# A change to a kernel

A Trainium2 kernel in raw Bass. Each change is traced through the code before it is run; then its result is given, and at the end why.

## The inputs

From the reference program:

~~~python
kernel_name = 'mk_gnn_resnorm_d4_gnn_r32_d0b686'
~~~

The reference program's inputs, by name, type and shape:

~~~text
x: float32 [3125, 256]
src: int32 [50000]
dst: int32 [50000]
edge_attr_3: float32 [50000, 3]
edge_weight: float32 [50000]
L0_gnn_weight: float32 [512, 256]
L0_gnn_bias: float32 [256]
L1_gnn_W: float32 [256, 256]
L1_gnn_a_src: float32 [8, 32]
L1_gnn_a_dst: float32 [8, 32]
L1_gnn_edge_W: float32 [256, 3]
L1_gnn_edge_b: float32 [256]
L1_gnn_bias: float32 [256]
L2_gnn_W_gcn: float32 [256, 64]
L2_gnn_b_gcn: float32 [64]
L2_gnn_g0: float32 [64]
L2_gnn_beta0: float32 [64]
L2_gnn_W1: float32 [64, 256]
L2_gnn_a_src1: float32 [4, 64]
L2_gnn_a_dst1: float32 [4, 64]
L2_gnn_b1: float32 [256]
L2_gnn_g1: float32 [256]
L2_gnn_beta1: float32 [256]
L2_gnn_W2: float32 [256, 256]
L2_gnn_a_src2: float32 [4, 64]
L2_gnn_a_dst2: float32 [4, 64]
L2_gnn_b2: float32 [256]
L2_gnn_g2: float32 [256]
L2_gnn_beta2: float32 [256]
L3_gnn_l0_w1: float32 [256, 256]
L3_gnn_l0_b1: float32 [256]
L3_gnn_l0_g1: float32 [256]
L3_gnn_l0_be1: float32 [256]
L3_gnn_l0_w2: float32 [256, 256]
L3_gnn_l0_b2: float32 [256]
L3_gnn_l0_g2: float32 [256]
L3_gnn_l0_be2: float32 [256]
L3_gnn_l1_w1: float32 [256, 256]
L3_gnn_l1_b1: float32 [256]
L3_gnn_l1_g1: float32 [256]
L3_gnn_l1_be1: float32 [256]
L3_gnn_l1_w2: float32 [256, 256]
L3_gnn_l1_b2: float32 [256]
L3_gnn_l1_g2: float32 [256]
L3_gnn_l1_be2: float32 [256]
L3_gnn_l2_w1: float32 [256, 256]
L3_gnn_l2_b1: float32 [256]
L3_gnn_l2_g1: float32 [256]
L3_gnn_l2_be1: float32 [256]
L3_gnn_l2_w2: float32 [256, 256]
L3_gnn_l2_b2: float32 [256]
~~~

## The kernel

This version passes the check below. Parts that the changes do not touch are left out, as marked.

~~~python
from contextlib import ExitStack
import concourse.bass as bass
from concourse import mybir
P = 128
N = 3125
NT = 25
NP = NT * P
E = 50000
ET = 392
EB, EQ = 4, 98
S = ET + NT - 1
SB, SQ = 4, 104
UN, HU = 16, 8
AU = 32
# ... lines 15 to 18 left out
CARRY = NC * CW - ET + 1
# ... lines 20 to 22 left out
HOLD, GRP = 8, 5
# ... lines 24 to 29 left out
GW = 272
# ... lines 31 to 38 left out
QU = 4
AK = 2 * 32 + 3 * 4
# ... lines 41 to 49 left out
AX = mybir.AxisListType
# ... lines 51 to 55 left out
def build(nc, a):
    with ExitStack() as ctx:
        def sb(name, shape, dt=F32):
            return ctx.enter_context(nc.sbuf_tensor(name, shape, dt))
        def sem(name):
            return ctx.enter_context(nc.semaphore(name))
        def dram(name, shape, dt=F32):
            return nc.dram_tensor(name, shape, dt).ap()
# ... lines 64 to 72 left out
        alpha = score_sb[:, NT * GW:NT * GW + S * 8].rearrange("p (s h) -> p s h", s=S)
# ... lines 74 to 92 left out
        iota_p = sb("iota_p", [P, 1])
        iota_m = sb("iota_m", [P, 1])
        ident = sb("ident", [P, P])
        before = sb("before", [P, P])
        ones = sb("ones", [P, P])
# ... lines 98 to 116 left out
        flat_s = shared_sb[:, 0:UN * GW]
        flat_o = onehot[:, :, :].rearrange("p u w -> p (u w)")
        attr_c = flat_s[0:AK, 0:QU * P].bitcast(BF16).rearrange("p (h k e) -> p h k e", h=2, k=QU)
        lo_hot = flat_s[:, 512:512 + UN * NT].rearrange("p (u t) -> p u t", u=UN)
        MIX1, MIX2 = NT + D // 8 + 1, NT + 3
        mixed1 = shared_sb[:, 6656:6656 + 2 * QU * 8 * MIX1].rearrange("p (r u h w) -> p r u h w", r=2, u=QU, h=8)
# ... lines 123 to 129 stand in the diff
        flat_h = score_sb[:, 0:NT * GW]
        wide = flat_a[:, 16 * GW:16 * GW + UN * P].bitcast(BF16).rearrange("p (q n e) -> p q n e", q=UN // QU, n=2)
        src_b = flat_a[:, 0:152].bitcast(BF16)[:, 0:3 * 4 * NT].rearrange("p (m h t) -> p m h t", m=3, h=4)
# ... lines 133 to 154 left out
        hot_t0 = flat_o[:, 0:1024].rearrange("p (h e) -> p h e", h=2)
# ... lines 156 to 179 left out
        ring = {"gcn": shared_sb[:, 0:HOLD * GRP * CW // 2].bitcast(BF16).rearrange("p (r c w) -> p r c w", r=HOLD, c=GRP),
# ... lines 181 to 196 left out
        ps = ctx.enter_context(nc.psum_tensor("ps", [P, 8, 512], F32))
        table = [dram(f"table{k}", (NP, D)) for k in range(3)]
        t_adj = dram("t_adj", (ACELLS, 1), BF16)
        t_key = dram("t_key", (S, P))
# ... lines 201 to 212 stand in the diff
        step_mm = sem("step_mm")
        step_acc = sem("step_acc")
        w_ready = sem("w_ready")
        dv = sem("dv")
        moved = [sem(f"moved{k}") for k in range(NACC)]
        attr_in = [sem(f"attr_in{h}") for h in range(2)]
        key_in = [sem(f"key_in{h}") for h in range(2)]
        adj_in = [sem(f"adj_in{r}") for r in range(HOLD)]
        adj_used = sem("adj_used")
        def runs(end, *names):
            return [(n + end, c) for n, c in names]
        def by_layer(name, *counts):
            return [(f"{name}{k}", c) for k, c in enumerate(counts)]
        turns = [(n, NT) for n in ("x2", "gcnt", "gatt1", "gatt2", "l2r", "x3", "gint0", "gint1")]
        dense = ("gcn", "gin0", "gin1", "gin2")
        parts = [(f"{c}{n}", 1 if c else (5 if n == "gcn" else NT)) for n in dense for c in ("", "c")]
        products = [(n, NT) for n in ("gcn", "gat1", "gat2", "gin_last")]
        gin = [(n, 2 * len(NODE_CHUNKS)) for n in ("gin_mm1_0", "gin_mm2_0", "gin_mm1_1", "gin_mm2_1", "gin_mm1_2")]
        norms = [(n, 1) for n in ("gcn", "gat1", "gat2", "gin0a", "gin0b", "gin1a", "gin1b", "gin2a")]
        rooted = [("ln0", NG)] + [(n, 1) for n in ("deg", "ln1", "bn_gcn", "bn_gat1", "bn_gat2", "ln2", "bn_gin0a", "bn_gin0b",
                                   "bn_gin1a", "bn_gin1b", "bn_gin2a", "ln3")]
        shared = [runs("_tp", *turns), runs("_ev", *turns), runs("_mm", *products), runs("_ev", *products),
                  gin, runs("_ev", *gin), [("var_" + n, c) for n, c in rooted], [("std_" + n, c) for n, c in rooted],
                  [("bnsc_" + n, c) for n, c in norms],
                  by_layer("al_t", 8, 4, 4), by_layer("scan_f", 8, 4, 4), by_layer("scan_r", 8, 4, 4), by_layer("peak_t", 8, 4, 4),
                  by_layer("peak_ev", 8, 4, 4), by_layer("ends", 2, 2, 2), by_layer("carried", 2, 2, 2), by_layer("carry_t", 2, 2, 2),
                  by_layer("segs_done", 1, 1, 1), by_layer("lrelu", 1, 1, 1), by_layer("alpha_sub", 1, 1, 1), by_layer("exp", 1, 1, 1),
                  by_layer("scores", 1, 1, 1), by_layer("ln", NG, 1, 1, 1), by_layer("gin_z", 1, 1, 1), by_layer("gin_h", 1, 1),
                  [(f"elu_neg{k}", 2) for k in (1, 2)], [(f"elu_exp{k}", 2) for k in (1, 2)],
                  [(f"{n}{k}", 1) for k in (1, 2) for n in ("gat_in", "self_sub", "gat_out")] + [("elu2", 1)],
                  [("self_w1", 1), ("self_w2", 1)],
# ... lines 244 to 249 stand in the diff
            base, signal = 0, sem("s_" + group[0][0])
            for name, n in group:
                stage[name] = (signal, base)
                base += n
        def done(name):
            if name not in stage:
                stage[name] = (sem("s_" + name), 0)
            return stage[name][0]
        def count(name, n):
            return done(name), stage[name][1] + n
        block = ctx.enter_context(nc.Block())
        IDX = {n: i for i, n in enumerate(ROWS)}
        COL = {n: i for i, n in enumerate(COLS)}
# ... lines 263 to 273 left out
        turn_at = {k: n for n, k in enumerate(turn_order)}
        product_at = {k: n for n, k in enumerate(product_order)}
# ... lines 276 to 287 left out
        def _(sp):
# ... lines 289 to 297 left out
            first = NP - CARRY
# ... lines 299 to 317 left out
            put(t_attr.rearrange("(b q) e -> q b e", b=SB), attr_b.rearrange("p b m e -> p b (m e)"), done("attr_out"))
# ... lines 319 to 323 left out
            def on_each(t, first, n):
                return t[bass.ds(first, n), :].rearrange("s e -> (s e)").unsqueeze(0).to_broadcast([P, n * P])
            sp.wait_ge(*count("key_out", 32))
            with sp.Fori(0, L0IT) as i:
                for q in range(L0N):
                    k, h = L0N * i + q, q % 2
                    sp.wait_ge(*count("key_used", k + 1))
                    sp.sem_inc(done("sp_go"), 1)
                    sp.dma_start(wide_key[:, h, :], on_each(t_key, i * L0U + q * L0H, L0H)).then_inc(key_in[h], 16)
                    sp.wait_ge(*count("l0_hot", k + 1))
                    sp.wait_ge(*count("l0_eq", k + 1))
                    sp.sem_inc(done("sp_go"), 1)
                    sp.dma_start(wide0[:, h, :], on_each(t_drel, i * L0U + q * L0H, L0H)).then_inc(wide0_in[h], 16)
                    sp.dma_start(wide_src[:, h, :], on_each(t_src, i * L0U + q * L0H, L0H)).then_inc(src_in[h], 16)
# ... lines 338 to 340 left out
            for g in range(NG):
# ... lines 342 to 346 left out
                for k in range(NACC):
                    into = flat_a[:, g * GRP * D:(g + 1) * GRP * D] if k == 0 else group_in[g][:, k - 1, :]
                    put(into.rearrange("p (t d) -> p t d", t=GRP), t_neigh[k][g * GRP * P:(g + 1) * GRP * P, :].rearrange("(t p) d -> p t d", p=P),
# ... lines 350 to 372 stand in the diff
                    at = lap * NC * GRP + j
                    if at >= HOLD:
                        sp.wait_ge(adj_used, at - HOLD + 1)
# ... lines 376 to 383 left out
            ring_in("gcn", 0, 0, NC * GRP)
            score_rows(1)
            sp.wait_ge(*count("gcn_mm", NT))
            put(weights[:, 2:4, 0:D], a["L2_gnn_W2"].rearrange("(c p) n -> p c n", p=P), done("ld_gat2"))
            score_rows(2)
            for l in range(3):
# ... lines 390 to 396 left out
                put(weights[:, 0:2, 0:D], a[f"L3_gnn_l{l}_w1"].rearrange("(c p) n -> p c n", p=P), done(f"ld_gin{l}"))
                put(weights[:, 2:4, 0:D], a[f"L3_gnn_l{l}_w2"].rearrange("(c p) n -> p c n", p=P), done(f"ld_gin{l}"))
# ... lines 399 to 405 left out
        def _(pool):
# ... lines 407 to 410 left out
            pool.iota(iota_p[:, :], [[0, 1]], 0, 1, allow_small_or_imprecise_dtypes=True).then_inc(done("iota"), 1)
            pool.memset(ones[:, :], 1.0).then_inc(done("iota"), 1)
            pool.wait_ge(*count("te", 1))
            for b in range(SB):
                at = bass.IndirectOffsetOnAxis(ap=te_i[:, b:b + 1], axis=0)
                pool.indirect_dma_start(key_i[:, b, :], None, a["dst2"], at).then_inc(done("key_rows"), 16)
                pool.indirect_dma_start(srow_i[:, b, :], None, a["src2"], at).then_inc(done("src_rows"), 16)
# ... lines 418 to 424 stand in the diff
                for u in range(L0H):
                    if not first:
                        pool.wait_ge(moved[u], 16 * k)
                    pool.sem_inc(done("l0_prev" if u == L0H - 1 else "pool_go"), 1)
                    pool.indirect_dma_start(t_neigh[u], bass.IndirectOffsetOnAxis(ap=idx_b[:, q * L0H + u:q * L0H + u + 1], axis=0),
                                            msg[:, q * L0H + u, :], None, compute_op=ALU.add).then_inc(moved[u], 16)
            pool.sem_inc(done("l0_prev"), 3)
            pool.wait_ge(*count("zero_tab", 16 * NACC * (NT + 1)))
            l0_scatter(0, 0, first=True)
            with pool.Fori(0, L0IT - 1) as i:
                for q in range(1, L0N + 1):
                    l0_scatter(L0N * i + q, q % L0N)
            for q in range(1, L0N):
                l0_scatter(L0N * (L0IT - 1) + q, q)
# ... lines 439 to 452 stand in the diff
                pool.wait_ge(*count("dst_mm", 3))
                pool.sem_inc(done("pool_go"), 1)
                for j in range(EDGES_T):
                    if j >= NACC:
                        pool.wait_ge(moved[j % NACC], 16 * (L0K + j // NACC))
                    pool.indirect_dma_start(t_adj, bass.IndirectOffsetOnAxis(ap=adj_x[:, j:j + 1], axis=0), counts[:, j:j + 1],
                                            None).then_inc(moved[j % NACC], 16)
            def carry_ends(name, ready):
                pool.wait_ge(*ready)
                for i, n in enumerate(SEQ):
                    if i >= 2:
                        pool.wait_ge(*count("agg_mm_" + name, i - 1))
                    pool.sem_inc(done("pool_go"), 1)
                    for k in range(CT):
                        last = pool.tensor_scalar(ends_at[:, i % 2, k, :], iota[:, :], carry_d[:, n, k:k + 1], None, ALU.is_equal)
# ... lines 468 to 473 stand in the diff
                        pool.wait_ge(idx_ready, (S // HU) * g + 4 * i + h + 1)
                        pool.sem_inc(done("pool_go"), 1)
                        for c in (2 * h, 2 * h + 1):
# ... lines 477 to 482 left out
                            pool.sem_inc(done("pool_go"), 1)
                            for u in range(c * GU, c * GU + GU):
                                pool.indirect_dma_start(slots[:, u, 0:w], None, tab, bass.IndirectOffsetOnAxis(ap=idx_a[:, u:u + 1], axis=0)
                                                        ).then_inc(gath[c] if c < NACC else moved[c - NACC], 16)
            adjacency()
# ... lines 488 to 494 stand in the diff
        @block.tensor
        def _(pe):
            pe.sem_inc(step_mm, AU)
            pe.sem_inc(done("l0_pre"), 2)
            pe.sem_inc(done("enc_free"), 2)
            pe.sem_inc(done("src_mm"), 2)
            pe.sem_inc(done("dst_mm"), 2)
            pe.sem_inc(done("l0_x"), 2)
            tn_regs = [pe.alloc_register(f"pe_tn{u}") for u in range(UN)]
            def tiles_of(first, n):
                pe.load(tn_regs[0:n], tn_i[0:1, bass.ds(first, n)])
# ... lines 506 to 516 left out
            for b in range(EB):
                mm = pe.matmul(ps[:, 0, 0:S], ones[0:EQ, :], mask_t[:, b, :], start=(b == 0), stop=(b == EB - 1))
            for o in range(SB):
                for b in range(EB):
                    mm = pe.matmul(ps[0:SQ, 1, o:o + 1], mask_t[:, b, o * SQ:(o + 1) * SQ], ones[0:EQ, 0:1],
# ... lines 522 to 578 left out
            def first_layer_nodes():
# ... lines 580 to 585 left out
                for g in range(NG + 2):
                    if g < NG:
                        now = range(GRP * g, GRP * g + GRP)
# ... lines 589 to 594 left out
                    if g >= 2:
                        now = range(GRP * (g - 2), GRP * (g - 2) + GRP)
# ... lines 597 to 600 left out
                        for t in now:
# ... lines 602 to 609 left out
            def node_rows(name, chunks, p, w, wait, n):
                pe.wait_ge(*count(wait, n))
                for t in range(NT):
                    if t >= 4:
                        pe.wait_ge(*count(name + "_ev", t - 3))
                    for j, c in enumerate(chunks):
# ... lines 616 to 619 left out
            def look_up(k, H):
                pe.wait_ge(*count(f"scores{k}", 1))
                ahead = 2 if k == 0 else 1
                with pe.Fori(0, S // UN) as i:
                    at = tiles_of(i * UN, UN)
                    for q in range(UN // QU):
                        n = 4 * (S // UN) * k + 4 * i + q
                        if k == 0:
                            pe.wait_ge(attr_in[q % 2], 48 * (2 * i + q // 2 + 1))
                            pe.wait_ge(*count("enc_done", 4 * i + q + 2))
                            for j in range(QU):
# ... lines 631 to 637 stand in the diff
                            if k == 0:
# ... lines 639 to 651 stand in the diff
                                mm = pe.matmul(ps[:, 2 + q % 2, 24 * j:24 * j + 24], hot, dst_b[:, bass.ds(at[q * QU + j], 1), :, :],
                                               start=True, stop=True)
                        mm.then_inc(done("dst_mm"), 1)
                pe.wait_ge(*count("dst_used", 4 * (S // UN) * (k + 1) + 2))
            def max_segments(k, H):
                pe.wait_ge(*count(f"lrelu{k}", 1))
                for h in range(H):
                    if h >= 4:
                        pe.wait_ge(*count(f"scan_f{k}", h - 3))
                    for b in range(SB):
                        mm = pe.transpose(ps[0:SQ, h % 4, b * P:(b + 1) * P], alpha[:, b * SQ:(b + 1) * SQ, h], ident[:, :])
# ... lines 663 to 680 left out
            def add_up(g, w):
                with pe.Fori(0, S // AU) as i:
# ... lines 683 to 791 left out
            for l in range(3):
# ... lines 793 to 800 left out
                pe.wait_ge(*count(f"ld_gin{l}", 32))
                def gin_mm(name, w0, src):
                    n = 0
                    for n0, w in NODE_CHUNKS:
                        for m in range(DC):
                            if n >= 4:
                                pe.wait_ge(*count(name + "_ev", n - 3))
                            for c in range(DC):
                                mm = pe.matmul(ps[:, 4 + n % 4, 0:w], weights[:, w0 + c, m * P:(m + 1) * P], src[:, c, n0:n0 + w],
# ... lines 810 to 818 left out
                else:
                    node_rows("gin_last", (2, 3), P, D, f"gin_z{l}", 1)
        @block.scalar
# ... lines 822 to 827 stand in the diff
                act.wait_ge(key_in[h], 8 * (k - h) + 16)
                act.wait_ge(*count("key_eq", k + 1))
                for j in range(L0H):
                    last = act.activation(key_gap[:, j * P:(j + 1) * P], wide_key[:, h, j * P:(j + 1) * P], ACT.Abs,
                                          bias=adj_nf[:, bass.ds(i * L0U + q * L0H + j, 1)])
# ... lines 833 to 835 left out
                act.activation(key_eq[:, h, :], key_gap, ACT.Relu, bias=ones[:, 0:1], scale=-1.0).then_inc(done("key_eq"), 1)
                act.wait_ge(*count("l0_pre", k + 3))
                act.wait_ge(*count("l0_prev", k + 1))
                act.activation(msg[:, q * L0H:q * L0H + L0H, :].rearrange("p u d -> p (u d)"),
                               ps[:, 4 + 2 * h:6 + 2 * h, :].rearrange("p b d -> p (b d)"), ACT.Copy).then_inc(done("l0_evac"), 1)
            act.sem_inc(done("key_eq"), 1)
# ... lines 842 to 844 left out
            with act.Fori(0, NT) as i:
                act.dma_start(by_source[:, :, bass.ds(i, 1), :].rearrange("p n c w -> p n (c w)"), nothing).then_inc(done("adj_zero"), 16)
# ... lines 847 to 850 left out
            def turned(name, n_tiles, p, c, dst, bank=0):
                for t in range(n_tiles):
                    act.wait_ge(*count(name + "_tp", t + 1))
                    act.activation(dst[0:p, 0:c, t * P:(t + 1) * P], ps[0:p, bank + t % 4, 0:c * P].rearrange("p (c n) -> p c n", c=c),
                                   ACT.Copy).then_inc(done(name + "_ev"), 1)
# ... lines 856 to 859 left out
            def rows_out(name, w, scale=None):
                for t in range(NT):
                    act.wait_ge(*count(name + "_mm", t + 1))
                    act.activation(hrows[:, t, 0:w], ps[:, 4 + t % 4, 0:w], ACT.Copy,
                                   scale=1.0 if scale is None else scale(t)).then_inc(done(name + "_ev"), 1)
            def encoded():
                with act.Fori(0, S // UN) as i:
                    for q in range(UN // QU):
                        n = 4 * i + q
# ... lines 869 to 874 stand in the diff
                        act.wait_ge(*count("dst_used", 4 * i + q + 1))
# ... lines 876 to 890 stand in the diff
            def first_indices(g):
                for h in range(AU // HU):
                    index(g, 0, h)
            def indices(g):
                with act.Fori(1, S // AU) as i:
                    for h in range(AU // HU):
                        index(g, i, h)
            def split(name, n, src, p0, rest, p1, ready):
                for t in range(n + 1):
                    if t < n:
                        act.wait_ge(*ready(t))
                        act.activation(p0(t), src(t), ACT.Copy).then_inc(done("p0_" + name), 1)
                    if t > 0:
                        act.wait_ge(*count("rest_" + name, t))
                        act.activation(p1(t - 1), rest(t - 1), ACT.Copy).then_inc(done("p1_" + name), 1)
            def weights_of(k, H):
                for h in range(H):
                    act.wait_ge(*count(f"peak_t{k}", h + 1))
                    act.activation(peak[:, :, h], ps[:, h % 4, 0:S], ACT.Copy).then_inc(done(f"peak_ev{k}"), 1)
                act.wait_ge(*count(f"alpha_sub{k}", 1))
                act.activation(alpha[:, :, 0:H], alpha[:, :, 0:H], ACT.Exp).then_inc(done(f"exp{k}"), 1)
            def turned_tile(kind, t, dst):
                n = turn_at[kind, t]
                act.wait_ge(*count("node_turn", n + 1))
                act.activation(dst, ps[:, n % 4, 0:D].rearrange("p (c n) -> p c n", c=DC), ACT.Copy).then_inc(done("node_turn_ev"), 1)
            def first_layer_nodes():
                for g in range(NG + 2):
# ... lines 918 to 920 left out
                    if 1 <= g <= NG:
                        now = slice(GRP * (g - 1), GRP * g)
                        act.wait_ge(*count("var_ln0", g))
                        act.activation(small[:, now, 1], small[:, now, 0], ACT.Sqrt).then_inc(done("std_ln0"), 1)
                    if g >= 2:
                        now = range(GRP * (g - 2), GRP * (g - 2) + GRP)
# ... lines 927 to 930 left out
                        for t in now:
                            turned_tile("l1", t, cols[:, :, t * P:(t + 1) * P])
                        for t in now:
                            n = product_at["l1", t]
                            act.wait_ge(*count("node_mm", n + 1))
                            act.activation(hrows[:, t, 0:GW], ps[:, 4 + n % 4, 0:GW], ACT.Copy).then_inc(done("l1_ev"), 1)
# ... lines 937 to 949 left out
            rows_out("gcn", 64, lambda t: deg[:, t, 1:2])
            five = lambda g: slice(GRP * g, GRP * g + GRP)
            split("gcn", 5, lambda g: hrows[:, five(g), 0:64], lambda g: h_gcn[:, five(g), 0, :], lambda g: rest_gcn[:, five(g), :],
# ... lines 953 to 958 left out
            act.activation(cols[0:64, 0, :], cols[0:64, 0, :], ACT.Identity, bias=bnsc[0:64, 0, 1:2],
                           scale=bnsc[0:64, 0, 0:1]).then_inc(done("gat_in1"), 1)
# ... lines 961 to 967 stand in the diff
                act.wait_ge(*count(f"self_sub{k}", 1))
                act.activation(small[:, :, 0:4], small[:, :, 0:4], ACT.Exp).then_inc(done(f"self_w{k}"), 1)
# ... lines 970 to 975 left out
            def biased(name, dst, bias):
                n = 0
                for n0, w in NODE_CHUNKS:
                    for m in range(DC):
                        act.wait_ge(*count(name, n + 1))
                        act.activation(dst[:, m, n0:n0 + w], ps[:, 4 + n % 4, 0:w], ACT.Identity,
                                       bias=vec(bias, m)).then_inc(done(name + "_ev"), 1)
                        n += 1
            def relu_scaled(name, buf, ready):
                act.wait_ge(*count("bnsc_" + name, 1))
                for c in range(DC):
                    last = act.activation(buf[:, c, :], buf[:, c, :], ACT.Relu, bias=bnsc[:, c, 1:2], scale=bnsc[:, c, 0:1])
                last.then_inc(done(ready), 1)
            for l in range(3):
# ... lines 990 to 995 left out
                act.activation(c_gin[:, :, :], ps[:, 0:2, :], ACT.Copy).then_inc(done(f"carry_ev_gin{l}"), 1)
# ... lines 997 to 1008 left out
        def _(dve):
# ... lines 1010 to 1014 left out
            dve.sem_inc(step_acc, RING)
            for name, n in (("src_used", 2), ("dst_used", 2), ("l0_eq", 2), ("l0_msg", 2), ("l0_hot", 2), ("key_used", 2), ("counted", 2)):
                dve.sem_inc(done(name), n)
# ... lines 1018 to 1115 left out
            dve.tensor_scalar(trash_p, iota_p[:, :], float(TRASH), None, ALU.add).then_inc(done("pre"), 1)
            dve.wait_ge(*count("pre", 1))
            def l0_hot(k, h):
                dve.wait_ge(wide0_in[h], 8 * (k - h) + 16)
                dve.wait_ge(*count("l0_x", k + 1))
                dve.tensor_scalar(hot_t0[:, h, :], wide0[:, h, :], iota_p[:, :], None, ALU.is_equal).then_inc(done("l0_hot"), 1)
            def l0_quarter(k, q, last=False):
                h = q % 2
                half = slice(h * L0H, h * L0H + L0H)
                now = bass.ds(k * L0H, L0H)
# ... lines 1126 to 1129 left out
                dve.tensor_tensor(eq[:, half, :], wide_src[:, h, :].rearrange("p (u e) -> p u e", u=L0H),
                                  src_xf[:, now].unsqueeze(2).to_broadcast([P, L0H, P]), ALU.is_equal).then_inc(done("l0_eq"), 1)
# ... lines 1132 to 1141 left out
                dve.tensor_reduce(cnt, v, AX.X, ALU.add).then_inc(done("l0_dv"), 1)
                dve.tensor_scalar(l0d, src_xf[:, now], -1.0, trash_p, ALU.mult, ALU.add).then_inc(done("l0_dv"), 1)
# ... lines 1144 to 1147 left out
                dve.tensor_tensor(idx_b[:, q * L0H:q * L0H + L0H], l0m, src_xf[:, now], ALU.add).then_inc(done("l0_sidx"), 1)
                dve.wait_ge(*count("key_eq", k + 2))
                dve.tensor_reduce(counted_f[:, now], key_eq[:, h, :].rearrange("p (u e) -> p u e", u=L0H), AX.X, ALU.add).then_inc(done("counted"), 1)
# ... lines 1151 to 1172 left out
            def fold(k, H, p, chunks, src_row, dst_row, loaded):
# ... lines 1174 to 1178 left out
                for j, r in enumerate((src_row, dst_row)):
                    link(dve.tensor_tensor(folded[0:p, 0:n, :], w[:, :, 0:D], row(r)[0:p, :].unsqueeze(1).to_broadcast([p, n, D]), ALU.mult))
                    last = dve.tensor_reduce(w[:, :, D + 8 * j:D + 8 * j + H], folded[0:p, 0:n, :].rearrange("p c (h d) -> p c h d", h=H),
                                             AX.X, ALU.add)
# ... lines 1183 to 1185 left out
            def node_scores(k, H, name):
# ... lines 1187 to 1189 left out
                else:
# ... lines 1191 to 1193 left out
                    dve.tensor_copy(src_b[:, 0, :, :], src)
                    link(dve.tensor_copy(dst_b[:, :, 0, :], node_s[:, :, 8:16]))
                    dve.tensor_tensor(src_r, src, src_b[:, 0, :, :], ALU.subtract)
                    link(dve.tensor_tensor(dst_r, node_s[:, :, 8:16], dst_b[:, :, 0, :], ALU.subtract))
                    dve.tensor_copy(src_b[:, 1, :, :], src_r)
                    link(dve.tensor_copy(dst_b[:, :, 1, :], dst_r))
                    dve.tensor_tensor(src_b[:, 2, :, :], src_r, src_b[:, 1, :, :], ALU.subtract)
                    dve.tensor_tensor(dst_b[:, :, 2, :], dst_r, dst_b[:, :, 1, :], ALU.subtract).then_inc(done(f"scores{k}"), 1)
            def edge_scores(k, H):
# ... lines 1203 to 1208 stand in the diff
                    dve.wait_ge(*count("sc_dv", first + per * i + 1))
                    for q in range(quarters):
                        n = 4 * (S // UN) * k + 4 * i + q
                        now = bass.ds(i * UN + q * QU, QU)
                        hot = lo_hot[:, q * QU:(q + 1) * QU, :].unsqueeze(2).to_broadcast([P, QU, H, NT])
                        mix1, mix2 = mixed1[:, q % 2], mixed2[:, q % 2]
                        if q >= 2:
                            dve.wait_ge(*count("sc_dv", first + per * i + q))
                        dve.wait_ge(*count("src_mm", n + 3))
                        if k == 0:
                            for b in range(2):
                                last = dve.tensor_tensor(mix1[:, 2 * b:2 * b + 2, :, 0:NT],
                                                         ps[:, b, 0:2 * NT * H].rearrange("p (u h t) -> p u h t", u=2, h=H),
                                                         hot[:, 2 * b:2 * b + 2], ALU.mult)
                            last.then_inc(done("src_used"), 1)
                            dve.wait_ge(*count("enc_done", 4 * i + q + 3))
                            dve.wait_ge(*count("dst_mm", n + 3))
                            dve.tensor_copy(mix1[:, :, :, NT + 32:NT + 33], ps[:, 4:8, D + 8:D + 16].unsqueeze(3))
                            last = dve.tensor_tensor(mix1[:, :, :, NT:NT + 32], enc[:, q * QU:q * QU + QU, :].rearrange("p u (h d) -> p u h d", h=8),
                                                     ps[:, 4:8, 0:D].rearrange("p u (h d) -> p u h d", h=8), ALU.mult)
                            last.then_inc(done("dst_used"), 1)
                            dve.wait_ge(*count("src_used", n + 3))
                            dve.wait_ge(*count("dst_used", n + 3))
                            dve.tensor_reduce(alpha[:, now, :], mix1, AX.X, ALU.add).then_inc(done("sc_dv"), 1)
                        else:
                            dve.tensor_tensor(mix2[:, :, :, 0:NT], ps[:, q % 2, 0:QU * NT * H].rearrange("p (u h t) -> p u h t", u=QU, h=H),
# ... lines 1235 to 1245 stand in the diff
                dve.scalar_tensor_tensor(al, al, 0.2, al, ALU.mult, ALU.max).then_inc(done(f"lrelu{k}"), 1)
                dve.wait_ge(*count(f"lrelu{k}", 1))
                for h in range(H):
# ... lines 1249 to 1287 left out
            def add_up(g, w, H):
                columns = ps[:, 7, 0:P]
                link(dve.tensor_copy(columns, iota[:, 0:P]))
                def prepare(i, h):
                    half, pair = slice(h * HU, h * HU + HU), slice(h % 2 * HU, h % 2 * HU + HU)
                    now = bass.ds(i * AU + h * HU, HU)
# ... lines 1294 to 1299 left out
                    dve.tensor_tensor(onehot[:, pair, :], columns.unsqueeze(1).to_broadcast([P, HU, P]),
                                      drel[:, now].unsqueeze(2).to_broadcast([P, HU, P]), ALU.is_equal).then_inc(oh_ready, 1)
# ... lines 1302 to 1353 left out
            def first_layer_nodes():
# ... lines 1355 to 1366 left out
                def spread(g):
                    now = range(GRP * g, GRP * g + GRP)
# ... lines 1369 to 1371 left out
                    for t in now:
                        last = dve.bn_stats(stats[:, t, 0:6], resid[:, t, :])
                    link(last)
                    for t in now:
                        last = dve.bn_aggr(mv[:, t, :], stats[:, t, 0:6])
                    link(last)
                    now = slice(GRP * g, GRP * g + GRP)
                    dve.tensor_scalar(small[:, now, 0], mv[:, now, 1], LN_EPS, None, ALU.add).then_inc(done("var_ln0"), 1)
                def centred(g):
                    now = slice(GRP * g, GRP * g + GRP)
                    dve.wait_ge(*count("std_ln0", g + 1))
                    link(dve.reciprocal(small[:, now, 2], small[:, now, 1]))
                    dve.scalar_tensor_tensor(small[:, now, 3], mv[:, now, 0], -1.0, small[:, now, 2], ALU.mult, ALU.mult).then_inc(done("ln0"), 1)
# ... lines 1385 to 1387 left out
                dve.memset(attr_c[:, :, :, :], 0.0).then_inc(done("attr_clear"), 1)
# ... lines 1389 to 1400 left out
                        centred(g - 2)
            first_layer_nodes()
# ... lines 1403 to 1408 stand in the diff
            link(dve.reciprocal(small[:, :, :], small[:, :, :]))
            acc4 = accum[:, :, 0:D].rearrange("p t (h d) -> p t h d", h=8)
# ... lines 1411 to 1414 left out
            dve.sem_inc(done("var_deg"), 1)
# ... lines 1416 to 1419 left out
            split("gcn", 5, lambda g: hrows[:, five(g), 0:64], lambda g: h_gcn[:, five(g), 0, :], lambda g: rest_gcn[:, five(g), :],
                  lambda g: h_gcn[:, five(g), 1, :], lambda g: h_gcn[:, five(g), 2, :])
            dve.wait_ge(adj_used, GRP)
            dve.tensor_reduce(c_gcn, ps[:, 0:4, 0:192].rearrange("p v (m d) -> p v d m", m=3), AX.X, ALU.add).then_inc(done("carry_ev_gcn"), 1)
# ... lines 1424 to 1426 left out
            for i, n in enumerate(SEQ):
                dve.wait_ge(*count("agg_mm_gcn", i + 1))
                w = 1 if i == 0 else 4
                last = dve.tensor_reduce(accum[:, 4 * n:4 * n + w, 0:64],
                                         ps[:, 4 * (i % 2):4 * (i % 2) + w, 0:192].rearrange("p v (m d) -> p v d m", m=3), AX.X, ALU.add)
# ... lines 1432 to 1443 left out
            for k in (1, 2):
# ... lines 1445 to 1456 left out
                dve.sem_inc(done(f"self_sub{k}"), 1)
# ... lines 1458 to 1477 left out
                dve.sem_inc(done("gat_in2" if k == 1 else "elu2"), 1)
# ... lines 1479 to 1551 left out
~~~

## The check

Each version is built for the chip and then run in the instruction-level simulator with its race detector on. The run must end, and the outputs must be finite and agree with the reference within bounds. A version can fail by a data race, a semaphore race, a deadlock, NaN or inf, wrong values, a read of memory that it has not written, or a refusal by the build. The simulator fills memory that was never written with NaN and refuses most reads of bytes that still belong to an earlier tile.

## Change 1, to the kernel above

~~~diff
--- before.py
+++ after.py
@@ -123,7 +123,8 @@
         mixed2 = shared_sb[:, 6656:6656 + 2 * QU * 4 * MIX2].rearrange("p (r u h w) -> p r u h w", r=2, u=QU, h=4)
         apart = flat_s[:, 3072:3072 + 2 * QU * P].rearrange("p (h e) -> p h e", h=2)
         hot_t = flat_o.rearrange("p (h n e) -> p h n e", h=2, n=2)
-        hot_b = flat_o[:, 0:2 * QU * P].bitcast(BF16).rearrange("p (h n e) -> p h n e", h=2, n=2)
+        hot_b = flat_o[:, :].bitcast(BF16).rearrange("p (q n e) -> p q n e", q=UN // QU, n=2)
+        hot_k = flat_s[:, 1024:1024 + 2 * QU * P].bitcast(BF16).rearrange("p (h n e) -> p h n e", h=2, n=2)
         enc = accum[:, 0:16, 0:D]
         segs = accum[0:SQ, :, :].rearrange("p t w -> p (t w)")[:, 0:8 * SB * P].rearrange("p (h b e) -> p h b e", h=8, b=SB)
         flat_a = accum[:, :, :].rearrange("p t w -> p (t w)")
@@ -201,12 +202,14 @@
         t_hi = dram("t_hi", (S, P), BF16)
         t_drel = dram("t_drel", (S, P), BF16)
         t_src = dram("t_src", (S, P))
+        t_hot = dram("t_hot", (S // QU, P, 2 * QU * P), BF16)
         t_neigh = [dram(f"t_neigh{k}", (NP + P, D)) for k in range(NACC)]
         t_attr = dram("t_attr", (S, 12 * P), BF16)
         gath = [sem(f"gath{c}") for c in range(NACC)]
         wide_in = [sem(f"wide_in{q}") for q in range(UN // QU)]
         src_in = [sem(f"src_in{h}") for h in range(2)]
         wide0_in = [sem(f"wide0_in{h}") for h in range(2)]
+        hot_kept = [sem(f"hot_kept{h}") for h in range(2)]
         idx_ready = sem("idx_ready")
         msg_ready = sem("msg_ready")
         oh_ready = sem("oh_ready")
@@ -244,6 +247,7 @@
                   [("p0_" + n, c) for n, c in parts], [("rest_" + n, c) for n, c in parts],
                   [("p1_" + n, c) for n, c in parts], [("split_" + n, c) for n, c in parts],
                   [("carry_ev_" + n, 1) for n in dense], [("carry_tp_" + n, 1) for n in dense[1:]],
+                  [("ld_" + n, 16) for n in ("w0", "w1", "gcn", "gat1")], [("ld_gat2", 16)] + by_layer("ld_gin", 32, 32, 32),
                   [("ends_" + n, NC) for n in dense], [("agg_mm_" + n, NC) for n in dense], [("agg_ev_" + n, NC) for n in dense]]
         stage = {}
         for group in shared:
@@ -350,23 +354,41 @@
                         done(f"ld_neigh{g % 2}"))
             def score_rows(k):
                 sp.wait_ge(*(count("node_mm", product_at["l0", NT - 1] + 1), count("gcnt_ev", NT), count("gat_in2", 1))[k])
-                with sp.Fori(0, S // UN) as i:
+                if k == 1:
+                    for h in range(2):
+                        sp.wait_ge(hot_kept[h], 16 * (S // QU // 2) + 16)
+                if k > 0:
+                    with sp.Fori(0, S // UN) as i:
+                        for q in range(UN // QU):
+                            sp.wait_ge(*count("dst_mm", 4 * (S // UN) * k + 4 * i + q - 1))
+                            sp.sem_inc(done("sp_go"), 1)
+                            sp.dma_start(hot_b[:, q, :, :].rearrange("p n e -> p (n e)"),
+                                         t_hot[bass.ds(4 * i + q, 1), :, :].rearrange("a p e -> p (a e)")).then_inc(wide_in[q], 16)
+                    return
+                def keep(i, q):
+                    sp.wait_ge(*count("hot_k", 4 * i + q + 2))
+                    sp.sem_inc(done("sp_go"), 1)
+                    sp.dma_start(t_hot[bass.ds(4 * i + q, 1), :, :].rearrange("a p e -> p (a e)"),
+                                 hot_k[:, q % 2, :, :].rearrange("p n e -> p (n e)")).then_inc(hot_kept[q % 2], 16)
+                def fetch(i, q):
+                    sp.wait_ge(*count("hot_s", 4 * i + q + 1))
+                    sp.sem_inc(done("sp_go"), 1)
+                    for j, t in enumerate((t_hi, t_drel)):
+                        sp.dma_start(wide[:, q, j, :], on_each(t, i * UN + q * QU, QU)).then_inc(wide_in[q], 16)
+                    sp.wait_ge(*count("attr_clear", 1))
+                    sp.wait_ge(*count("enc_free", 4 * i + q + 1))
+                    for b in range(3):
+                        sp.dma_start(attr_c[32 * b:32 * b + 12, q % 2, :, :],
+                                     t_attr.rearrange("s (r e) -> r s e", r=12)[:, bass.ds(i * UN + q * QU, QU), :]
+                                     ).then_inc(attr_in[q % 2], 16)
+                for q in range(UN // QU):
+                    fetch(0, q)
+                with sp.Fori(1, S // UN) as i:
                     for q in range(UN // QU):
-                        n = 4 * (S // UN) * k + 4 * i + q
-                        sp.wait_ge(*count("hot_s", n + 1))
-                        sp.sem_inc(done("sp_go"), 1)
-                        if k > 0:
-                            sp.wait_ge(*count("hot_t", n - S // QU + 1))
-                            sp.sem_inc(done("sp_go"), 1)
-                        for j, t in enumerate((t_hi, t_drel)):
-                            sp.dma_start(wide[:, q, j, :], on_each(t, i * UN + q * QU, QU)).then_inc(wide_in[q], 16)
-                        if k == 0:
-                            sp.wait_ge(*count("attr_clear", 1))
-                            sp.wait_ge(*count("enc_free", 4 * i + q + 1))
-                            for b in range(3):
-                                sp.dma_start(attr_c[32 * b:32 * b + 12, q % 2, :, :],
-                                             t_attr.rearrange("s (r e) -> r s e", r=12)[:, bass.ds(i * UN + q * QU, QU), :]
-                                             ).then_inc(attr_in[q % 2], 16)
+                        keep(i - 1, q)
+                        fetch(i, q)
+                for q in range(UN // QU):
+                    keep(S // UN - 1, q)
             adj_view = t_adj.rearrange("(n p g w) o -> n g p (w o)", n=NC, p=P, g=NT // GRP)
             def ring_in(into, lap, first, last):
                 for j in range(first, last):
@@ -418,7 +440,6 @@
                 pool.indirect_dma_start(ew_g[:, b, :], None, a["ew2"], at).then_inc(done("ew_rows"), 16)
                 pool.indirect_dma_start(attr_g[:, b, :], None, a["attr"], at).then_inc(done("attr_rows"), 16)
             pool.sem_inc(done("hot_s"), UN // QU)
-            pool.sem_inc(done("hot_t"), UN // QU)
             def l0_scatter(k, q, first=False):
                 pool.wait_ge(*count("l0_evac", k + 3))
                 pool.wait_ge(*count("l0_sidx", k + 1))
@@ -439,14 +460,6 @@
             for u in range(L0H):
                 pool.wait_ge(moved[u], 16 * L0K)
             pool.sem_inc(done("l0_scat_all"), 1)
-            def one_hots(k):
-                with pool.Fori(0, S // UN) as i:
-                    for q in range(UN // QU):
-                        n = 4 * (S // UN) * k + 4 * i + q
-                        pool.wait_ge(wide_in[q], 32 * ((S // UN) * k + i + 1))
-                        pool.wait_ge(*count("dst_mm", n + 1))
-                        pool.sem_inc(done("pool_go"), 1)
-                        pool.tensor_scalar(hot_b[:, q % 2, 1, :], wide[:, q, 1, :], iota_p[:, :], None, ALU.is_equal).then_inc(done("hot_t"), 1)
             def adjacency():
                 pool.wait_ge(*count("adj_zero", 16 * NT))
                 pool.wait_ge(*count("counts", 1))
@@ -468,6 +481,9 @@
                     last.then_inc(done("ends_" + name), 1)
             def gathers(g, tab, w, ready, n):
                 pool.wait_ge(*count(ready, n))
+                if g == 0:
+                    for h in range(2):
+                        pool.wait_ge(hot_kept[h], 16 * (S // QU // 2) + 16)
                 pool.wait_ge(*count("sc_dv", (UN // QU + 1) * (S // UN) * (g + 1)))
                 with pool.Fori(0, S // AU) as i:
                     for h in range(AU // HU):
@@ -488,7 +504,6 @@
             gathers(0, table[0], D, "table0", 16)
             carry_ends("gcn", (step_mm, AU + S))
             for k in (1, 2):
-                one_hots(k)
                 gathers(k, table[k], D, f"table{k}", 16)
             for l in range(3):
                 carry_ends(f"gin{l}", (step_mm, AU + 3 * S) if l == 0 else count(f"agg_mm_gin{l - 1}", NC))
@@ -631,7 +646,10 @@
                                 mm = pe.matmul(ps[:, 2 + j // 2, (j % 2) * D:(j % 2) * D + D], attr_c[:, q % 2, j, :], attr_wb[:, :],
                                                start=True, stop=True)
                             mm.then_inc(done("enc_free"), 1)
-                        pe.wait_ge(*count("hot_s", n + 1 + UN // QU))
+                        if k == 0:
+                            pe.wait_ge(*count("hot_s", n + 1 + UN // QU))
+                        else:
+                            pe.wait_ge(wide_in[q], 32 * (S // UN) + 16 * ((S // UN) * (k - 1) + i + 1))
                         pe.wait_ge(*count("src_used", n + ahead))
                         for j in range(QU):
                             out = ps[:, j // 2, (j % 2) * NT * H:(j % 2 + 1) * NT * H] if k == 0 else ps[:, q % 2, j * NT * H:(j + 1) * NT * H]
@@ -639,13 +657,13 @@
                                 mm = pe.matmul(out, hot_t[:, q % 2, 0, j * P:(j + 1) * P], src_ht[:, :, :], start=True, stop=True)
                                 continue
                             for m in range(3):
-                                mm = pe.matmul(out, hot_b[:, q % 2, 0, j * P:(j + 1) * P], src_b[:, m, :, :], start=(m == 0), stop=(m == 2))
+                                mm = pe.matmul(out, hot_b[:, q, 0, j * P:(j + 1) * P], src_b[:, m, :, :], start=(m == 0), stop=(m == 2))
                         mm.then_inc(done("src_mm"), 1)
+                        pe.wait_ge(*count("dst_used", n + ahead))
                         if k > 0:
-                            pe.wait_ge(*count("hot_t", n - S // QU + 1 + UN // QU))
-                        pe.wait_ge(*count("dst_used", n + ahead))
+                            pe.wait_ge(*count("dst_copied", n - S // QU + 1))
                         for j in range(QU):
-                            hot = (hot_t if k == 0 else hot_b)[:, q % 2, 1, j * P:(j + 1) * P]
+                            hot = hot_t[:, q % 2, 1, j * P:(j + 1) * P] if k == 0 else hot_b[:, q, 1, j * P:(j + 1) * P]
                             if k == 0:
                                 mm = pe.matmul(ps[:, 4 + j, 0:GW], hot, hrows[:, bass.ds(at[q * QU + j], 1), :], start=True, stop=True)
                             else:
@@ -822,6 +840,10 @@
         def _(act):
             act.sem_inc(done("l0_evac"), 2)
             act.sem_inc(done("enc_done"), 2)
+            act.sem_inc(done("hot_k"), 1)
+            act.sem_inc(done("dst_copied"), 2)
+            for h in range(2):
+                act.sem_inc(hot_kept[h], 16)
             act.wait_ge(*count("pre", 1))
             def l0_evac(i, q):
                 k, h = L0N * i + q, q % 2
@@ -869,6 +891,7 @@
                         act.wait_ge(wide_in[q], 32 * (i + 1))
                         act.wait_ge(*count("dst_mm", n + 1))
                         act.wait_ge(*count("hot_s", n + UN // QU))
+                        act.wait_ge(*count("hot_k", n + 1))
                         act.activation(apart[:, :, :], wide[:, q, :, :], ACT.Abs, bias=iota_m[:, :]).then_inc(done("apart"), 1)
                         act.wait_ge(*count("apart", n + 1))
                         act.activation(hot_t[:, q % 2, :, :], apart[:, :, :], ACT.Relu, bias=ones[:, 0:1], scale=-1.0).then_inc(done("hot_s"), 1)
@@ -876,15 +899,18 @@
                         act.wait_ge(*count("enc_free", 4 * i + q + 3))
                         act.activation(enc[:, q * QU:q * QU + QU, :], ps[:, 2:4, :].rearrange("p b (j d) -> p (b j) d", j=2),
                                        ACT.Relu).then_inc(done("enc_done"), 1)
-            def src_one_hots(k):
+                        act.wait_ge(hot_kept[q % 2], 8 * (4 * i + q - q % 2) + 16)
+                        act.activation(hot_k[:, q % 2, :, :], apart[:, :, :], ACT.Relu, bias=ones[:, 0:1], scale=-1.0).then_inc(done("hot_k"), 1)
+            def dst_copies(k):
+                first = (UN // QU + 1) * (S // UN) * k
                 with act.Fori(0, S // UN) as i:
                     for q in range(UN // QU):
                         n = 4 * (S // UN) * k + 4 * i + q
-                        act.wait_ge(wide_in[q], 32 * ((S // UN) * k + i + 1))
-                        act.wait_ge(*count("src_mm", n + 1))
-                        act.activation(apart[:, q % 2, :], wide[:, q, 0, :], ACT.Abs, bias=iota_m[:, :]).then_inc(done("apart"), 1)
-                        act.wait_ge(*count("apart", 4 * (S // UN) * k + 4 * i + q + 1))
-                        act.activation(hot_b[:, q % 2, 0, :], apart[:, q % 2, :], ACT.Relu, bias=ones[:, 0:1], scale=-1.0).then_inc(done("hot_s"), 1)
+                        act.wait_ge(*count("dst_used", n + 3))
+                        act.wait_ge(*count("sc_dv", first + (UN // QU + 1) * i + (q if q >= 2 else q - 1)))
+                        act.activation(mixed2[:, q % 2, :, :, NT:NT + 3],
+                                       ps[:, 2 + q % 2, 0:24 * QU].rearrange("p (u m h) -> p u h m", u=QU, m=3)[:, :, 0:4, :],
+                                       ACT.Copy).then_inc(done("dst_copied"), 1)
             def index(g, i, h):
                 act.wait_ge(step_mm, S * g + AU * i + HU * h + HU)
                 act.activation(idx_a[:, h * HU:h * HU + HU], src_x[:, bass.ds(i * AU + h * HU, HU)], ACT.Copy).then_inc(idx_ready, 1)
@@ -961,7 +987,7 @@
             for k in (1, 2):
                 rows_out(f"gat{k}", GW)
                 put_table(k)
-                src_one_hots(k)
+                dst_copies(k)
                 first_indices(k)
                 weights_of(k, 4)
                 indices(k)
@@ -1203,6 +1229,11 @@
                 quarters = UN // QU
                 per = quarters + 1
                 first = per * (S // UN) * k
+                def summed(i, q):
+                    n = 4 * (S // UN) * k + 4 * i + q
+                    dve.wait_ge(*count("src_used", n + 3))
+                    dve.wait_ge(*count("dst_copied", n - S // QU + 3))
+                    dve.tensor_reduce(alpha[:, bass.ds(i * UN + q * QU, QU), 0:4], mixed2[:, q % 2], AX.X, ALU.add).then_inc(done("sc_dv"), 1)
                 with dve.Fori(0, S // UN) as i:
                     dve.tensor_tensor(lo_hot, iota[:, 0:NT].unsqueeze(1).to_broadcast([P, UN, NT]),
                                       src_lo[:, bass.ds(i * UN, UN)].unsqueeze(2).to_broadcast([P, UN, NT]), ALU.is_equal).then_inc(done("sc_dv"), 1)
@@ -1235,11 +1266,11 @@
                                               hot, ALU.mult).then_inc(done("src_used"), 1)
                             dve.wait_ge(*count("dst_mm", n + 3))
                             d4 = ps[:, 2 + q % 2, 0:24 * QU].rearrange("p (u m h) -> p u h m", u=QU, m=3)
-                            dve.tensor_copy(mix2[:, :, :, NT:NT + 3], d4[:, :, 0:4, :])
                             dve.tensor_reduce(peak[:, now, 4:8], d4[:, :, 4:8, :], AX.X, ALU.add).then_inc(done("dst_used"), 1)
-                            dve.wait_ge(*count("src_used", n + 3))
-                            dve.wait_ge(*count("dst_used", n + 3))
-                            dve.tensor_reduce(alpha[:, now, 0:4], mix2, AX.X, ALU.add).then_inc(done("sc_dv"), 1)
+                            if q >= 1:
+                                summed(i, q - 1)
+                    if k > 0:
+                        summed(i, quarters - 1)
                 dve.wait_ge(*count("sc_dv", first + per * (S // UN)))
             def softmax(k, H):
                 al = alpha[:, :, 0:H]
@@ -1403,6 +1434,8 @@
             node_scores(0, 8, "l1_ev")
             edge_scores(0, 8)
             softmax(0, 8)
+            for h in range(2):
+                dve.wait_ge(hot_kept[h], 16 * (S // QU // 2) + 16)
             link(dve.memset(slots[:, :, D + 8:D + 9], 1.0))
             add_up(0, D + 9, 8)
             link(dve.tensor_scalar(small[:, :, :], accum[:, :, D:D + 8], 1e-10, None, ALU.max))
~~~

### Trace

1. The hunks in order.
- Views: `hot_b` grows to four quarters of all `flat_o`; new `hot_k` at `flat_s[:, 1024:2048]`, bf16 [P,2,2,512].
- New DRAM `t_hot` [104,128,1024] bf16; new semaphores `hot_kept[0..1]`.
- `shared`: `ld_w0, ld_w1, ld_gcn, ld_gat1` share one semaphore; `ld_gat2, ld_gin0..2` share another.
- `score_rows`: k=0 gets `fetch` and `keep` (`hot_k` to `t_hot`); k>0 loads `t_hot` into `hot_b[:, q]` on `wide_in[q]`.
- Pool: `hot_t` seed and `one_hots` removed; `gathers(0)` waits on `hot_kept`.
- PE `look_up`: k>0 waits on `wide_in[q]` and `dst_copied`, reads `hot_b[:, q]`.
- ACT: seeds `hot_k`=1, `dst_copied`=2, `hot_kept[h]`=16; writes `hot_k`; `dst_copies` replaces `src_one_hots` and reads PSUM bank `2+q%2` into `mixed2`.
- DVE: the d4 copy leaves; the reduce moves to `summed`, one quarter late; a `hot_kept` wait after `softmax(0, 8)`.

2. Constants. S = 392+25-1 = 416, S//UN = 26, S//QU = 104, per = 5. `first` is 130 for k=1 and 260 for k=2. `hot_k` covers floats 1024..2048 of `flat_s`; `attr_c` ends at 512, `lo_hot` at 912, `apart` starts at 3072. No overlap among these, and no new SBUF allocation. `hot_t` is fp32 [2,2,512], which matches `apart`'s 1024 floats per slot, so `flat_o` holds 2048 floats, or 4096 bf16 = 4×2×512. The new `hot_b` fits exactly.

3. `hot_k` and `hot_kept` in layer 0. ACT writes `hot_k[:, q%2]` for quarter n, bringing `hot_k` to n+2; `keep` waits for `4*i+q+2` = n+2. Does ACT overwrite a slot still being stored? Its wait is `8*(n - n%2)+16`: n=0 and 1 need 16 (the seed), n=2 needs 32 on `hot_kept[0]`, which is keep 0; n=103 needs 832 = 16+51×16 on `hot_kept[1]`, keep 101. Keep n+2 needs `hot_k` n+2, which needs keep n complete, so one DMA is in flight per semaphore. The final value 16×52+16 = 848 matches the waits in SP, Pool and DVE. The Abs that rewrites `apart` waits for `hot_k` n+1, the previous quarter's read.

4. Can SP and ACT block each other? SP order: fetch 0..3, keep 0, fetch 4, keep 1. Fetch 2 needs `enc_free` 3, PE's encode 0, which needs `enc_done` 2 (seed). Fetch 3 needs encode 1, which needs ACT's enc 0, placed before the `hot_kept` wait. ACT's `hot_k` n needs keep n-2, which SP issues after fetch n+1; that fetch needs encode n-1, done earlier. The chain points backward at every trip. Fetch 4 overwrites `wide[:, 0]` after `hot_s` ≥ 5, unchanged.

5. Loads of `hot_b` for k>0. `wide_in[q]` stands at 832 after layer 0 and gains 16 per trip; PE waits for `832 + 16*(26*(k-1)+i+1)`: 848 at k=1, i=0; 1264 at k=2, i=0. These agree. Slot q is last read by the dst matmuls of quarter n-4, whose increment makes `dst_mm` n-1 (seed 2); SP waits for `n - 1`. Matmuls complete in program order by the Trainium skill, "TensorE: Matmul & The Clock Gate", so the src matmuls are covered too. At n=104 the wait is only 103, while `hot_t` aliases these bytes, but `score_rows(1)` first waits `gcnt_ev` NT, whose PE turns come long after `look_up(0)`. `t_hot` is complete by the 848 waits at k=1. Whether `onehot` use in `add_up` has ended rests on `gcnt_ev` and `gat_in2`, whose producers follow that aggregation; those lines are left out.

6. PSUM bank `2+q%2`. PE writes it for quarter n; DVE reads it after `dst_mm` n+3 and raises `dst_used` to n+3; ACT reads it after `dst_used` n+3. The Trainium skill, "PSUM — Partial Sum Buffer", warns that two readers on one bank collide; here ACT starts after DVE finishes. PE's rewrite at n+2 waits for `dst_copied` (n+2)-104+1; with m = n-104, copy m leaves m+3, and the wait is m+3. Closed. DVE meanwhile reads the other parity bank and src bank `(q+1)%2`.

7. `mixed2` against `summed`. `sc_dv` within trip i, base B = first+5i: `lo_hot` B+1, summed 0..3 give B+2..B+5. ACT's copy at q=2 waits B+2 (summed 0, same slot), q=3 waits B+3. At q=0 it waits B-1, summed 2 of the previous trip; q=1 waits B, summed 3 of the previous trip. Both slots are right. At k=1, i=0, q=0 the value 129 was passed in layer 0. `summed(i, q)` waits `src_used` n+3 and `dst_copied` m+3, both of its writers.

8. DVE's own write of `mix2[..., 0:NT]`. For q≥2 it waits B+q: at q=2, summed 0 was issued at the end of q=1, so B+2 arrives. At q=0 and 1 the wait B+1 follows summed 3 of the previous trip, since `lo_hot` increments after it. Does a cycle form? summed q-1 needs copy q-1, which needs `dst_used` of q-1 and `sc_dv` at most B+q-1, all earlier. The total stays five per trip, so `first + 130` and Pool's `gathers` count hold. `lo_hot` is rewritten after summed 3, which waited on `src_used` of q=3; the reads of `lo_hot` are finished.

9. Neighbours of the new ACT copy: consecutive copies write opposite slots, and copy n+2 follows summed n, which followed copy n. An fp32 Copy from PSUM to SBUF with a permuted free pattern is legal for ACT. Removed blocks took the waits on `hot_t` and k>0 `hot_s`; no printed line still waits on them. `apart` and `wide` are unused for k>0. Values: `hot_k` is Relu(1-|x-p|), exact 0/1 in bf16, with index 0 from `t_hi` and 1 from `t_drel` as before.

10. The merged load semaphores. The Trainium skill, "DMA: Bandwidth & Descriptors", says two DMAs in flight on one semaphore can fill each other's count. Group two: `ld_gat2` base 0, `ld_gin0` base 16, wait 48. The gin loads overwrite `weights[:, 2:4]`, the target of the `ld_gat2` load, so a wait must precede them in lines 390 to 396, which are left out; the same holds between gin layers. Group one: bases 0, 16, 32, 48, and a wait for `ld_w0` at 16 is sound only if `ld_w1` is issued later than that completion. The issuing lines for these four loads are not printed. The counts of 16 imply one DMA each; 32 for gin matches two `put` lines and `count(f"ld_gin{l}", 32)`.

11. Weighing. Every printed count, slot and bank closes. The riskiest printed access is ACT's read of bank `2+q%2`, closed by `act.wait_ge(*count("dst_used", n + 3))` and PE's `dst_copied` wait. The open point is the shared semaphore of `ld_w0..ld_gat1`, which would be a semaphore race if two loads overlap; no printed line shows that overlap. The first write of `hot_k` over earlier users of `flat_s` follows PE's `enc_free`, inside `look_up(0)`. The forecast is a pass, with a semaphore race the likeliest alternative.

Verdict before the run: it passes the check (chance of passing: 62 in 100).

### Result

The version passed the check. It also gave the right result on a Trainium2 chip.

## Why change 1 passed

A near version failed with a data race:

~~~text
PsumBankConflict: PSUM bank conflict (core 0): DVE READ(ps) and the earlier Activation READ(ps) both use PSUM bank 2, partitions 0-31, and nothing orders them: the earlier instruction is Activation instruction #1350 and engine DVE is only synchronized with Activation instructions through #1348.
Prior Instruction I-12344 : ACT Activation wait:S[s_sc_dv]>=R[Activation_tmp_12341] out=[dt.float32@shared_sb_set+6681:[[10752, 128], [28, 16], [1, 3]]] in=[dt.float32@ps_set+1024:[[4096, 128], [24, 4], [1, 4], [8, 3]], 0, 1, 0] func=ActivationFunctionType.Copy  update:S[s_dst_copied]++1
[cut]
~~~

From that version to this one:

~~~diff
--- before.py
+++ after.py
@@ -907,5 +907,5 @@
                     for q in range(UN // QU):
                         n = 4 * (S // UN) * k + 4 * i + q
-                        act.wait_ge(*count("dst_mm", n + 3))
+                        act.wait_ge(*count("dst_used", n + 3))
                         act.wait_ge(*count("sc_dv", first + (UN // QU + 1) * i + (q if q >= 2 else q - 1)))
                         act.activation(mixed2[:, q % 2, :, :, NT:NT + 3],
~~~

The most fragile place is PSUM bank `2 + q % 2`. The change gives it a second reader: ACT's copy into `mixed2` in `dst_copies`, beside DVE's `tensor_reduce(peak[:, now, 4:8], d4[:, :, 4:8, :], ...)`.

The rule comes from the Trainium skill, "PSUM — Partial Sum Buffer": two engines on one bank × quadrant at once collide, read against read and on disjoint columns too. The message agrees.

The near version had `act.wait_ge(*count("dst_mm", n + 3))`, the same wait DVE has. Both readers were released by PE, and nothing ordered them. The message names I-12344, which updates `s_dst_copied`, reads `ps_set+1024` (bank 2) and writes `shared_sb_set+6681` (6656 + NT): ACT's copy at even q. The DVE read is likely the reduce into `peak`.

This version has `act.wait_ge(*count("dst_used", n + 3))`. With seed 2, the reduce of quarter n raises `dst_used` to n+3, so ACT starts after DVE ends. PE's rewrite at quarter n+2 waits `dst_copied` at n−101, the value the copy of quarter n leaves. DVE's next read of that bank follows that rewrite through `dst_mm`.

Before the change, for k > 0, the copy and the reduce were both DVE instructions, so the bank had one reading engine. The near version on a chip: not run.

The trace in hindsight. The forecast was right. Step 6 decided it: it named the two readers of bank `2+q%2` and closed them with the `dst_used` wait, the one line the near version lacks.

Resting on left-out lines: step 2 (the size of `flat_o`, inferred), step 5 (`onehot` free after `gcnt_ev` and `gat_in2`), step 9 (the value of `iota_m`) and step 10 (issue order of the loads on the merged semaphores). The check raised no race at those places, so the doubt over `ld_w0`..`ld_gat1` is settled for the simulator; the chip run gave the right result.

To carry over. When a PSUM read moves from DVE to ACT while DVE still reads the same bank, check that one reader waits on the other's completion count, not both on the matmul's. Check also that the next matmul into that bank waits on the later reader.
